# A change to a kernel

A Trainium2 kernel in Tile. Each change is traced through the code before it is run; then its result is given, and at the end why.

## The inputs

From the reference program:

~~~python
kernel_name = 'mk_flamingo_gated_d2_seqx_r4_c6ae40'
~~~

The reference program's inputs, by name, type and shape:

~~~text
x: float32 [16, 128, 512]
ctx_512: float32 [16, 128, 128]
g_xattn: float32 [2]
g_ffn: float32 [2]
L0_xattn_Wq: float32 [2048, 512]
L0_xattn_w_kc_q: float32 [16, 128, 384]
L0_xattn_w_kc_kv: float32 [16, 128, 128]
L0_xattn_W_qr: float32 [16, 384, 64]
L0_xattn_W_kr: float32 [16, 128, 64]
L0_xattn_Wo: float32 [512, 2048]
L0_ffn_Wr: float32 [512, 8]
L0_ffn_br: float32 [8]
L0_ffn_W1: float32 [512, 2048]
L0_ffn_b1: float32 [2048]
L0_ffn_W2: float32 [2048, 512]
L0_ffn_b2: float32 [512]
L0_ffn_A1: float32 [8, 16, 512]
L0_ffn_B1: float32 [8, 2048, 16]
L0_ffn_A2: float32 [8, 16, 2048]
L0_ffn_B2: float32 [8, 512, 16]
L1_xattn_Wq: float32 [512, 512]
L1_xattn_Wkv_expand: float32 [1024, 128]
L1_xattn_Wout: float32 [512, 512]
L1_ffn_U: float32 [8, 512, 64]
L1_ffn_V: float32 [8, 64, 512]
L1_ffn_W1: float32 [512, 512]
L1_ffn_b1: float32 [512]
L1_ffn_W2: float32 [512, 8]
L1_ffn_b2: float32 [8]
~~~

## The kernel

This version passes the check below. Parts that the changes do not touch are left out, as marked.

~~~python
from contextlib import ExitStack
import concourse.bass as bass
import concourse.tile as tile
from concourse import mybir
from concourse.bass import ts
from concourse.masks import make_causal_mask, make_identity
from concourse._compat import with_exitstack
F32 = mybir.dt.float32
AF = mybir.ActivationFunctionType
ALU = mybir.AluOpType
AX = mybir.AxisListType
PSUM = bass.MemoryType.PSUM
P = 128
NB = 16
D = 512
ND = D // P
GB = 4
NG = NB // GB
GT = GB * P
H = 16
NPAIR = H // 2
R = 64
QC = 3
FF = 2048
NF = FF // P
E = 8
ER = 16
# ... lines 28 to 33 stand in the diff
@with_exitstack
# ... lines 35 to 41 stand in the diff
    m_vT, m_uT, m_w1, m_b1, m_w2, m_b2,
    out,
):
    nc = tc.nc
    const = ctx.enter_context(tc.tile_pool(name="const", bufs=1))
    xp = ctx.enter_context(tc.tile_pool(name="xp", bufs=1))
    wp = ctx.enter_context(tc.tile_pool(name="wp", bufs=1))
    lnp = ctx.enter_context(tc.tile_pool(name="lnp", bufs=2))
    ps_mm = ctx.enter_context(tc.tile_pool(name="ps_mm", bufs=4, space=PSUM))
    ps_tr = ctx.enter_context(tc.tile_pool(name="ps_tr", bufs=2, space=PSUM))
    ps_acc = ctx.enter_context(tc.tile_pool(name="ps_acc", bufs=2, space=PSUM))
    def mm_tile(name):
        return ps_mm.tile([P, 512], F32, tag="mm", name=name)
    def tr_tile(name):
        return ps_tr.tile([P, 512], F32, tag="tr", name=name)
    def acc_tile(name):
        return ps_acc.tile([P, 512], F32, tag="acc", name=name)
    flip = [0]
    def evacuate(dst, src):
        flip[0] ^= 1
        if flip[0]:
            nc.vector.tensor_copy(dst, src)
        else:
            nc.scalar.copy(dst, src)
    ident = const.tile([P, P], F32, name="ident")
    make_identity(nc, ident)
    causal = const.tile([P, P], F32, name="causal")
    make_causal_mask(nc, causal, mask_val=MASKED)
    eps_t = const.tile([P, 1], F32, name="eps_t")
    nc.gpsimd.memset(eps_t, EPS)
    order = const.tile([P, E], F32, name="order")
    for e in range(E):
        nc.gpsimd.memset(order[:, e : e + 1], float(E - e))
    xt = []
    for b in range(NB):
        t = xp.tile([P, D], F32, tag=f"x{b}", name=f"x{b}")
        xt.append(t)
# ... lines 79 to 94 stand in the diff
        n = f"{layer}_{g}"
        xnT = lnp.tile([P, ND, GT], F32, tag="xnT", name=f"xnT_{n}", bufs=1)
        mv = lnp.tile([P, GB, 2], F32, tag="mv", name=f"mv_{n}")
        for i in range(GB):
            st = lnp.tile([P, 6], F32, tag="st", name=f"st_{n}_{i}")
            nc.vector.bn_stats(st, xt[g * GB + i])
            nc.vector.bn_aggr(mv[:, i, :], st)
        rstd = lnp.tile([P, GB], F32, tag="rstd", name=f"rstd_{n}")
        nc.scalar.activation(rstd, mv[:, :, 1], AF.Sqrt, bias=eps_t)
        nc.vector.reciprocal(rstd, rstd)
        for i in range(GB):
            xn = lnp.tile([P, D], F32, tag="xn", name=f"xn_{n}_{i}")
            nc.vector.tensor_scalar(
                xn, xt[g * GB + i], mv[:, i, 0:1], rstd[:, i : i + 1],
                ALU.subtract, ALU.mult,
            )
            tr = tr_tile(f"xtr_{n}_{i}")
            for c in range(ND):
                nc.tensor.transpose(tr[:, ts(c, P)], xn[:, ts(c, P)], ident)
            evacuate(xnT[:, :, ts(i, P)], tr.rearrange("p (c t) -> p c t", t=P))
        return xnT
    def residual(b, ps, gate):
        nc.vector.scalar_tensor_tensor(xt[b], ps, gate, xt[b], ALU.mult, ALU.add)
    def exp_normalised(small, src, dst, n):
        nmx = small.tile([P, 4], F32, tag="nmx", name=f"nmx_{n}")
        nc.vector.tensor_reduce(
            nmx, src.rearrange("p (i l) -> p i l", l=P), AX.X, ALU.max, negate=True
        )
        den = small.tile([P, 4], F32, tag="den", name=f"den_{n}")
        for i in range(4):
            nc.scalar.activation(
                dst[:, ts(i, P)], src[:, ts(i, P)], AF.Exp,
                bias=nmx[:, i : i + 1], accum_out=den[:, i : i + 1],
            )
        rden = small.tile([P, 4], F32, tag="rden", name=f"rden_{n}")
        nc.vector.reciprocal(rden, den)
        d3 = dst.rearrange("p (i l) -> p i l", l=P)
        nc.gpsimd.tensor_tensor(
# ... lines 133 to 138 stand in the diff
                out=kv, in_=kvc[g * GB : (g + 1) * GB].rearrange("b l d -> l b d")
            )
            return kv
        def rope(g, kv):
            kvr = ap.tile([P, GB, P], F32, tag="kvr", name=f"kvr_{g}", bufs=1)
            rot = ap.tile([P, GB, P], F32, tag="e", name=f"rot_{g}", bufs=3)
            half = P // 2
            cos_b = cos_sb.unsqueeze(1).to_broadcast([P, GB, P])
            nc.gpsimd.tensor_tensor(kvr, kv, cos_b, ALU.mult)
            for lo, hi in ((0, half), (half, 0)):
                nc.gpsimd.tensor_tensor(
                    rot[:, :, lo : lo + half], kv[:, :, hi : hi + half],
                    sin_sb[:, lo : lo + half].unsqueeze(1).to_broadcast([P, GB, half]),
                    ALU.mult,
                )
            nc.gpsimd.tensor_tensor(
                kvr[:, :, :half], kvr[:, :, :half], rot[:, :, :half], ALU.subtract
            )
            nc.gpsimd.tensor_tensor(
                kvr[:, :, half:], kvr[:, :, half:], rot[:, :, half:], ALU.add
            )
            tr = tr_tile(f"kvtr_{g}")
            for i in range(GB):
                nc.tensor.transpose(tr[:, ts(i, P)], kvr[:, i, :], ident)
            kvT = ap.tile([P, GT], F32, tag="kv", name=f"kvT_{g}", bufs=1)
            evacuate(kvT, tr)
            return kvr, kvT
        def key(g, p, kvT):
            k_ps = mm_tile(f"k_ps{g}_{p}")
            nc.tensor.matmul(k_ps, wkr_sb[:, ts(p, P)], kvT, start=True, stop=True)
            k_p = ap.tile([P, GT], F32, tag=f"k{p}", name=f"k_{g}_{p}", bufs=1)
            evacuate(k_p, k_ps)
            return k_p
        def query(g, p, xnT):
            q_ps = mm_tile(f"q_ps{g}_{p}")
            for c in range(ND):
                nc.tensor.matmul(
                    q_ps, fq[:, c, ts(p, P)], xnT[:, c, :],
                    start=(c == 0), stop=(c == ND - 1),
                )
            q_p = ap.tile([P, GT], F32, tag=f"q{p}", name=f"q_{g}_{p}", bufs=1)
            evacuate(q_p, q_ps)
# ... lines 181 to 183 left out
        with tc.tile_pool(name="fold", bufs=3, side="right") as fp:
            kv_0 = load_kv(0)
            for b in range(GB):
                nc.scalar.dma_start(out=xt[b], in_=x[b])
            loaded = []
            def load_pair(p):
                wq_p = fp.tile([P, 2, D], F32, tag="wq", name=f"wq_{p}")
                wcq_p = fp.tile([P, 2, QC, P], F32, tag="wcq", name=f"wcq_{p}")
                wqr_p = fp.tile([P, 2, QC, R], F32, tag="wqr", name=f"wqr_{p}")
                hs = slice(2 * p, 2 * p + 2)
                nc.sync.dma_start(
                    out=wcq_p, in_=wcqT[hs].rearrange("h (p c) k -> p h c k", c=QC)
                )
                nc.sync.dma_start(
                    out=wqr_p, in_=wqr[hs].rearrange("h (p c) r -> p h c r", c=QC)
# ... lines 199 to 203 left out
                loaded.append((wq_p, wcq_p, wqr_p))
            load_pair(0)
            nc.scalar.dma_start(out=cos_sb, in_=cos_t)
            nc.scalar.dma_start(out=sin_sb, in_=sin_t)
            nc.scalar.dma_start(out=wkr_sb, in_=wkr)
            nc.scalar.dma_start(out=gates[:, 0:2], in_=g_x.partition_broadcast(P))
            nc.scalar.dma_start(out=gates[:, 2:4], in_=g_f.partition_broadcast(P))
            nc.scalar.activation(gates, gates, AF.Tanh)
            def fold_first(p):
                _, wcq_p, wqr_p = loaded[p]
                m_sb = fp.tile([P, 2, R], F32, tag="m", name=f"m_{p}")
                for j in range(2):
                    m_ps = mm_tile(f"m_ps{p}_{j}")
# ... lines 217 to 221 left out
                    nc.vector.tensor_copy(m_sb[:, j, :], m_ps[:, ts(j, R)])
                return m_sb
            def fold_second(p, m_sb):
                wq_p = loaded[p][0]
                for j in range(2):
                    f_ps = mm_tile(f"f_ps{p}_{j}")
                    for c in range(ND):
                        nc.tensor.matmul(
                            f_ps[:, ts(c, P)], wq_p[:, j, ts(c, P)], m_sb,
                            start=True, stop=True,
                        )
                    nc.scalar.copy(
                        fq[:, :, ts(2 * p + j, R)],
                        f_ps.rearrange("p (c r) -> p c r", r=P)[:, :, ts(j, R)],
# ... lines 236 to 240 left out
            for p in range(NPAIR):
                m_now = m_next
                if p + 3 < NPAIR:
                    load_pair(p + 3)
                if p + 1 < NPAIR:
                    m_next = fold_first(p + 1)
                fold_second(p, m_now)
                k_0.append(key(0, p, kvT_0))
                if p == 0:
                    xnT_0 = layernorm_T("a0", 0)
                q_0.append(query(0, p, xnT_0))
            for p in range(NPAIR):
                wckv_p = fp.tile([P, 2, P], F32, tag="wckv", name=f"wckv_{p}", bufs=4)
                nc.sync.dma_start(
                    out=wckv_p, in_=wckv[2 * p : 2 * p + 2].rearrange("h k d -> k h d")
                )
                wo_p = fp.tile([P, 2, D], F32, tag="wo", name=f"wo_{p}", bufs=4)
                nc.sync.dma_start(
                    out=wo_p,
                    in_=woT[2 * p * P : (2 * p + 2) * P, :].rearrange("(h p) d -> p h d", p=P),
                )
                for j in range(2):
                    o_ps = mm_tile(f"o_ps{p}_{j}")
                    nc.tensor.matmul(
                        o_ps, wckv_p[:, j, :], wo_p[:, j, :], start=True, stop=True
                    )
# ... lines 267 to 273 stand in the diff
        nc.sync.dma_start(out=a1_sb, in_=f_a1T.rearrange("(c p) r -> p c r", p=P))
        b1_sb = wf.tile([P, FF], F32, name="b1_sb")
        nc.sync.dma_start(out=b1_sb, in_=f_b1T)
        a2_sb = wf.tile([P, NF, E * ER], F32, name="a2_sb")
        nc.sync.dma_start(out=a2_sb, in_=f_a2T.rearrange("(c p) r -> p c r", p=P))
        b2_sb = wf.tile([P, D], F32, name="b2_sb")
        nc.sync.dma_start(out=b2_sb, in_=f_b2T)
# ... lines 281 to 288 stand in the diff
            if g == 0:
                kvr, k_r, q_r = kvr_0, k_0, q_0
            else:
                kvr, kvT = rope(g, load_kv(g))
                xnT = layernorm_T("a0", g)
                k_r, q_r = [], []
                for p in range(NPAIR):
                    k_r.append(key(g, p, kvT))
                    q_r.append(query(g, p, xnT))
            def attend(i, hf):
                scores = [mm_tile(f"s_ps{g}_{i}_{hf}_{j}") for j in range(2)]
                for n in range(4):
                    p = 4 * hf + n
                    for j in range(2):
                        rows = slice(j * R, (j + 1) * R)
                        nc.tensor.matmul(
                            scores[j][:, ts(n, P)],
                            q_r[p][rows, ts(i, P)], k_r[p][rows, ts(i, P)],
                            start=True, stop=True,
                        )
                es = []
                for j in range(2):
                    n = f"{g}_{i}_{hf}_{j}"
                    e = ap.tile([P, 4 * P], F32, tag="e", name=f"e_{n}", bufs=3)
                    exp_normalised(sp, scores[j], e, f"a0_{n}")
                    es.append(e)
                return es
            def gather(i, hf, es):
                cx = []
                for j in range(2):
                    n = f"{g}_{i}_{hf}_{j}"
                    tr = tr_tile(f"etr_{n}")
                    for m in range(4):
                        nc.tensor.transpose(tr[:, ts(m, P)], es[j][:, ts(m, P)], ident)
                    eT = ap.tile([P, 4 * P], F32, tag="eT", name=f"eT_{n}")
                    evacuate(eT, tr)
                    c_ps = acc_tile(f"c_ps{n}")
                    nc.tensor.matmul(c_ps, kvr[:, i, :], eT, start=True, stop=True)
                    c_sb = ap.tile(
                        [P, 4 * P], F32, tag=f"c{hf}{j}", name=f"c_{n}", bufs=1
                    )
                    evacuate(c_sb, c_ps)
                    cx.append(c_sb)
                return cx
            steps = [(i, hf) for i in range(GB) for hf in range(2)]
            ahead, cx = attend(*steps[0]), {}
            for s, (i, hf) in enumerate(steps):
                now = ahead
                if s + 1 < len(steps):
                    ahead = attend(*steps[s + 1])
                cx[hf] = gather(i, hf, now)
                if hf == 0:
                    continue
                o_ps = mm_tile(f"y_ps{g}_{i}")
                for h in range(H):
                    nc.tensor.matmul(
                        o_ps, cx[h // 8][h % 2][:, ts(h % 8 // 2, P)], fo[:, h, :],
                        start=(h == 0), stop=(h == H - 1),
                    )
                residual(g * GB + i, o_ps, gate_x[0])
    w2_sb = wp.tile([P, NF, D], F32, tag="w32a", name="w2_sb")
    for s in range(2):
        rows = slice(s * FF // 2, (s + 1) * FF // 2)
        nc.sync.dma_start(
            out=w2_sb[:, s * NF // 2 : (s + 1) * NF // 2, :],
            in_=f_w2[rows].rearrange("(c p) d -> p c d", p=P),
        )
    aqo_sb = wp.tile([P, 2 * ND, D], F32, tag="w16", name="aqo_sb")
    nc.sync.dma_start(out=aqo_sb[:, :ND, :], in_=a_wqT.rearrange("(c p) d -> p c d", p=P))
    nc.sync.dma_start(out=aqo_sb[:, ND:, :], in_=a_woT.rearrange("(c p) d -> p c d", p=P))
    akv_sb = wp.tile([P, 2 * D], F32, tag="w4", name="akv_sb")
    nc.sync.dma_start(out=akv_sb, in_=a_wkvT)
    with tc.tile_pool(name="f0", bufs=1) as fp, tc.tile_pool(name="f0t", bufs=4) as tp, \
            tc.tile_pool(name="f0s", bufs=1) as sp:
        for g in range(NG):
            xnT = layernorm_T("f0", g)
            r_ps = mm_tile(f"r_ps{g}")
            for i in range(GB):
                for c in range(ND):
                    nc.tensor.matmul(
                        r_ps[:, ts(i, E)], xnT[:, c, ts(i, P)], wr_sb[:, c, :],
                        start=(c == 0), stop=(c == ND - 1),
                    )
            def small(name, w=E):
                shape = [P, GB, w] if w > 1 else [P, GB]
                return sp.tile(shape, F32, tag=name, name=f"{name}_{g}")
            def per_token(v):
                return v.unsqueeze(2).to_broadcast([P, GB, E])
            pr = small("pr")
            nc.vector.tensor_tensor(
                pr, r_ps[:, : GB * E].rearrange("p (i e) -> p i e", e=E),
                br_sb.unsqueeze(1).to_broadcast([P, GB, E]), ALU.add,
# ... lines 381 to 383 left out
            nc.vector.tensor_tensor(pr, pr, per_token(top), ALU.subtract)
            nc.scalar.activation(pr, pr, AF.Exp)
            tot = small("tot", 1)
            nc.vector.tensor_reduce(tot, pr, AX.X, ALU.add)
            nc.vector.reciprocal(tot, tot)
            nc.vector.tensor_tensor(pr, pr, per_token(tot), ALU.mult)
            w_k, sel_k = [], []
            for k in range(2):
# ... lines 392 to 395 left out
                nc.vector.tensor_tensor(
                    sel, sel, order.unsqueeze(1).to_broadcast([P, GB, E]), ALU.mult
# ... lines 398 to 401 left out
                if k == 0:
                    nc.vector.scalar_tensor_tensor(pr, sel, -4.0, pr, ALU.mult, ALU.add)
                w_k.append(w)
                sel_k.append(sel)
            wsum = small("wsum", 1)
            nc.vector.tensor_tensor(wsum, w_k[0], w_k[1], ALU.add)
            selT, wT = [], []
            for k in range(2):
                for what, dst in (("sel", selT), ("w", wT)):
                    wide = tp.tile([P, GB * E, ER], F32, tag="t", name=f"{what}x_{g}_{k}")
                    if what == "sel":
                        src = sel_k[k].rearrange("p i e -> p (i e)")
                        nc.gpsimd.tensor_copy(
                            wide, src.unsqueeze(2).to_broadcast([P, GB * E, ER])
                        )
                    else:
                        nc.gpsimd.tensor_copy(
                            wide.rearrange("p (i e) r -> p i (e r)", e=E),
                            w_k[k].unsqueeze(2).to_broadcast([P, GB, P]),
                        )
                    wide = wide.rearrange("p (i e) r -> p i (e r)", e=E)
                    tr = tr_tile(f"{what}tr_{g}_{k}")
                    for i in range(GB):
                        nc.tensor.transpose(tr[:, ts(i, P)], wide[:, i, :], ident)
                    t = fp.tile([P, GT], F32, tag=f"{what}T{k}", name=f"{what}T_{g}_{k}")
                    evacuate(t, tr)
                    dst.append(t)
            t_ps = mm_tile(f"t_ps{g}")
            for c in range(ND):
                nc.tensor.matmul(
                    t_ps, a1_sb[:, c, :], xnT[:, c, :], start=(c == 0), stop=(c == ND - 1)
                )
            t1 = []
            for k in range(2):
                t = fp.tile([P, GT], F32, tag=f"t1_{k}", name=f"t1_{g}_{k}")
                nc.vector.scalar_tensor_tensor(
                    t, t_ps, LORA_SCALE, selT[k], ALU.mult, ALU.mult
                )
                t1.append(t)
            t2_ps = [acc_tile(f"t2_ps{g}_{k}") for k in range(2)]
            mix = []
            def up(f):
                h_ps = mm_tile(f"h_ps{g}_{f}")
                for c in range(ND):
                    nc.tensor.matmul(
                        h_ps, w1_sb[:, c, ts(f, P)], xnT[:, c, :],
                        start=(c == 0), stop=(c == ND - 1),
                    )
                base = tp.tile([P, GT], F32, tag="t", name=f"base_{g}_{f}")
                nc.scalar.activation(
                    base, h_ps, AF.Identity, bias=bias1_sb[:, f : f + 1]
                )
                act = []
                for k in range(2):
                    l_ps = mm_tile(f"l_ps{g}_{f}_{k}")
                    nc.tensor.matmul(
                        l_ps, b1_sb[:, ts(f, P)], t1[k], start=True, stop=True
                    )
                    a = tp.tile([P, GT], F32, tag="t", name=f"a_{g}_{f}_{k}")
                    nc.vector.tensor_tensor(a, l_ps, base, ALU.add)
                    nc.scalar.activation(a, a, AF.Gelu_apprx_tanh)
                    nc.vector.tensor_tensor(a, a, wT[k], ALU.mult)
                    act.append(a)
                m = fp.tile([P, GT], F32, tag=f"mix{f}", name=f"mix_{g}_{f}")
                nc.gpsimd.tensor_tensor(m, act[0], act[1], ALU.add)
                mix.append(m)
# ... lines 468 to 471 left out
                        t2_ps[k], a2_sb[:, f, :], act[k],
                        start=(f == 0), stop=(f == NF - 1),
                    )
            for f in range(NF):
                adapt(f, up(f))
            t2 = []
            for k in range(2):
                t = tp.tile([P, GT], F32, tag="t", name=f"t2_{g}_{k}")
                nc.vector.scalar_tensor_tensor(
                    t, t2_ps[k], LORA_SCALE, selT[k], ALU.mult, ALU.mult
                )
                t2.append(t)
            nc.gpsimd.tensor_tensor(t2[0], t2[0], t2[1], ALU.add)
            for i in range(GB):
                y_ps = mm_tile(f"fy_ps{g}_{i}")
                for f in range(NF):
                    nc.tensor.matmul(
                        y_ps, mix[f][:, ts(i, P)], w2_sb[:, f, :],
                        start=(f == 0), stop=False,
                    )
                nc.tensor.matmul(
                    y_ps, t2[0][:, ts(i, P)], b2_sb, start=False, stop=True
                )
                y = tp.tile([P, D], F32, tag="t", name=f"fy_{g}_{i}")
                nc.vector.scalar_tensor_tensor(
# ... lines 497 to 659 stand in the diff
        np.float32(10000.0), np.arange(0, P, 2, dtype=np.float32) / np.float32(P)
    )
    freqs = np.arange(P, dtype=np.float32)[:, None] * inv.astype(np.float32)[None, :]
    sin = np.repeat(np.sin(freqs), 2, axis=-1).astype(np.float32)
    cos = np.repeat(np.cos(freqs), 2, axis=-1).astype(np.float32)
    return sin, cos
def kernel(**inputs):
    import numpy as np
    import concourse.bacc as bacc
    from concourse.bass_utils import run_bass_kernel_spmd as run
    a = {k: np.asarray(v) for k, v in inputs.items()}
    sin, cos = _rope_tables()
# ... lines 672 to 677 stand in the diff
        "wcqT": a["L0_xattn_w_kc_q"].transpose(0, 2, 1),
        "wqr": a["L0_xattn_W_qr"],
        "wckv": a["L0_xattn_w_kc_kv"],
        "woT": a["L0_xattn_Wo"].T,
        "wkr": a["L0_xattn_W_kr"].transpose(1, 0, 2).reshape(P, H * R),
        "sin_t": sin,
        "cos_t": cos,
        "f_wr": a["L0_ffn_Wr"],
        "f_br": a["L0_ffn_br"],
        "f_w1": a["L0_ffn_W1"],
        "f_b1": a["L0_ffn_b1"],
        "f_w2": a["L0_ffn_W2"],
        "f_b2": a["L0_ffn_b2"],
        "f_a1T": a["L0_ffn_A1"].reshape(E * ER, D).T,
        "f_b1T": a["L0_ffn_B1"].transpose(0, 2, 1).reshape(E * ER, FF),
        "f_a2T": a["L0_ffn_A2"].reshape(E * ER, FF).T,
        "f_b2T": a["L0_ffn_B2"].transpose(0, 2, 1).reshape(E * ER, D),
        "a_wqT": a["L1_xattn_Wq"].T,
        "a_wkvT": a["L1_xattn_Wkv_expand"].T,
        "a_woT": a["L1_xattn_Wout"].T,
        "m_vT": a["L1_ffn_V"].reshape(K2 * R2, D).T,
        "m_uT": a["L1_ffn_U"].transpose(0, 2, 1).reshape(K2 * R2, D),
        "m_w1": a["L1_ffn_W1"],
        "m_b1": a["L1_ffn_b1"],
        "m_w2": a["L1_ffn_W2"],
# ... lines 703 to 706 left out
    for name, v in arrays.items():
        v = np.ascontiguousarray(v)
        sent[f"in_{name}"] = v
        aps.append(
            nc.dram_tensor(
# ... lines 712 to 714 left out
    aps.append(nc.dram_tensor("out_0", (NB, P, D), F32, kind="ExternalOutput").ap())
# ... lines 716 to 719 left out
~~~

## The check

Each version is built for the chip and then run in the instruction-level simulator with its race detector on. The run must end, and the outputs must be finite and agree with the reference within bounds. A version can fail by a data race, a semaphore race, a deadlock, NaN or inf, wrong values, a read of memory that it has not written, or a refusal by the build. The simulator fills memory that was never written with NaN and refuses most reads of bytes that still belong to an earlier tile. Tile gives a tile its slot at its first write; tiles of one tag take their slots in the order in which the code first writes them, while other ready work may be reordered; a deadlock over slots is found when the kernel is built. The race detector takes semaphore waits and drains, with what follows from them, as order. Queue order serves between TensorE's matmuls and transposes, except in the row-tile case below; on another engine it does not order a compute instruction's write after an earlier compute instruction's read, whatever the distance. It also counts as data races, when nothing orders them, two engines on one PSUM bank and 32-partition quadrant, reads included; two matmuls from different row tiles of one tiling mode into one bank and quadrant; and two Pool instructions in which different Q7 cores both read or both write the same 16 partitions, the cores being counted from each operand's start partition. A wait on an engine's compute instruction covers its earlier compute instructions. Most reads of SBUF or PSUM bytes last written under another tensor's name are refused, padding included.

## Change 1, to the kernel above

~~~diff
--- before.py
+++ after.py
@@ -28,6 +28,9 @@
 LORA_SCALE = 2.0
 HD = 32
 K2 = 8
+BK = 32
+NK = P // BK
+AHEAD = 2
 R2 = 64
 EPS = 1e-5
 MASKED = -3.4028234663852886e38
@@ -35,7 +38,7 @@
 def kernel_body(
     ctx: ExitStack,
     tc: tile.TileContext,
-    x, kvc, g_x, g_f,
+    x, kvc, kvcT, g_x, g_f,
     wq, wcqT, wqr, wckv, woT, wkr, sin_t, cos_t,
     f_wr, f_br, f_w1, f_b1, f_w2, f_b2, f_a1T, f_b1T, f_a2T, f_b2T,
     a_wqT, a_wkvT, a_woT,
@@ -79,16 +82,14 @@
     gates = const.tile([P, 4], F32, name="gates")
     gate_x = [gates[:, i : i + 1] for i in range(2)]
     gate_f = [gates[:, 2 + i : 3 + i] for i in range(2)]
-    cos_sb = const.tile([P, P], F32, name="cos_sb")
-    sin_sb = const.tile([P, P], F32, name="sin_sb")
     wkr_sb = wp.tile([P, H * R], F32, tag="w4", name="wkr_sb")
     fq = wp.tile([P, ND, H * R], F32, tag="w16", name="fq")
     fo = wp.tile([P, H, D], F32, tag="w32a", name="fo")
     wr_sb = const.tile([P, ND, E], F32, name="wr_sb")
     br_sb = const.tile([P, E], F32, name="br_sb")
     bias1_sb = const.tile([P, NF], F32, name="bias1_sb")
-    bias2_sb = const.tile([P, D], F32, name="bias2_sb")
-    mw2_sb = const.tile([P, ND, K2], F32, name="mw2_sb")
+    mw2_sb = const.tile([P, ND, BK], F32, name="mw2_sb")
+    nc.gpsimd.memset(mw2_sb, 0.0)
     mb1_sb = const.tile([P, ND], F32, name="mb1_sb")
     mb2_sb = const.tile([P, K2], F32, name="mb2_sb")
     def layernorm_T(layer, g):
@@ -133,6 +134,8 @@
             d3, d3, rden.unsqueeze(2).to_broadcast([P, 4, P]), ALU.mult
         )
     with tc.tile_pool(name="a0", bufs=2) as ap, tc.tile_pool(name="a0s", bufs=3) as sp:
+        cos_sb = ap.tile([P, P], F32, name="cos_sb", bufs=1)
+        sin_sb = ap.tile([P, P], F32, name="sin_sb", bufs=1)
         def load_kv(g):
             kv = ap.tile([P, GB, P], F32, tag="kv", name=f"kv_{g}", bufs=1)
             nc.sync.dma_start(
@@ -267,7 +270,8 @@
                     evacuate(fo[:, 2 * p + j, :], o_ps)
         for b in range(GB, NB):
             nc.scalar.dma_start(out=xt[b], in_=x[b])
-        wf = ctx.enter_context(tc.tile_pool(name="wf", bufs=1, side="right"))
+        wf_pool = tc.tile_pool(name="wf", bufs=1, side="right")
+        wf = wf_pool.__enter__()
         w1_sb = wf.tile([P, ND, FF], F32, tag="w1_sb", name="w1_sb")
         nc.sync.dma_start(out=w1_sb, in_=f_w1.rearrange("(c p) f -> p c f", p=P))
         a1_sb = wf.tile([P, ND, E * ER], F32, name="a1_sb")
@@ -281,8 +285,9 @@
         nc.sync.dma_start(out=wr_sb, in_=f_wr.rearrange("(c p) e -> p c e", p=P))
         nc.sync.dma_start(out=br_sb, in_=f_br.partition_broadcast(P))
         nc.sync.dma_start(out=bias1_sb, in_=f_b1.rearrange("(c p) -> p c", p=P))
+        bias2_sb = wf.tile([P, D], F32, name="bias2_sb")
         nc.sync.dma_start(out=bias2_sb, in_=f_b2.partition_broadcast(P))
-        nc.sync.dma_start(out=mw2_sb, in_=m_w2.rearrange("(c p) e -> p c e", p=P))
+        nc.sync.dma_start(out=mw2_sb[:, :, :K2], in_=m_w2.rearrange("(c p) e -> p c e", p=P))
         nc.sync.dma_start(out=mb1_sb, in_=m_b1.rearrange("(c p) -> p c", p=P))
         nc.sync.dma_start(out=mb2_sb, in_=m_b2.partition_broadcast(P))
         for g in range(NG):
@@ -497,163 +502,283 @@
                     y, bias2_sb, wsum[:, i : i + 1], y_ps, ALU.mult, ALU.add
                 )
                 residual(g * GB + i, y, gate_f[0])
-    mw_sb = wf.tile([P, 3 * ND, D], F32, tag="w1_sb", name="mw_sb")
+    wf_pool.__exit__(None, None, None)
+    wm = ctx.enter_context(tc.tile_pool(name="wm", bufs=1, side="right"))
+    mw_sb = wm.tile([P, 3 * ND, D], F32, name="mw_sb")
     for i, w in enumerate((m_w1, m_vT, m_uT)):
         nc.sync.dma_start(
             out=mw_sb[:, i * ND : (i + 1) * ND, :], in_=w.rearrange("(c p) d -> p c d", p=P)
         )
-    with tc.tile_pool(name="a1", bufs=2) as ap, tc.tile_pool(name="a1s", bufs=3) as sp:
+    scratch = wp.tile([P, 4, H, P], F32, tag="w32a", name="scratch")
+    nc.gpsimd.memset(scratch[:, : AHEAD + 1], 0.0)
+    with tc.tile_pool(name="l1", bufs=2) as ap, tc.tile_pool(name="l1s", bufs=3) as sp, \
+            tc.tile_pool(name="l1d", bufs=2, space=bass.MemoryType.DRAM) as dp:
         scale = 1.0 / float(HD) ** 0.5
         causal_b = causal.unsqueeze(1).to_broadcast([P, 4, P])
-        for g in range(NG):
-            kv = ap.tile([P, GB, P], F32, tag="kv", name=f"kv1_{g}", bufs=1)
+        other = ap.tile([P, H, P], F32, tag="eb", name="other_blocks", bufs=1)
+        tokens = {}
+        def moments(layer, g):
+            mv = tokens.get((layer, g))
+            if mv is None:
+                mv = sp.tile([P, GB, 2], F32, tag=f"mv_{layer}", name=f"mv_{layer}_{g}")
+                tokens[layer, g] = mv
+                if layer == "a1":
+                    for i in range(GB):
+                        moment(layer, g, i)
+            return mv
+        def moment(layer, g, i):
+            st = lnp.tile([P, 6], F32, tag="st", name=f"st_{layer}_{g}_{i}")
+            nc.vector.bn_stats(st, xt[g * GB + i])
+            nc.vector.bn_aggr(moments(layer, g)[:, i, :], st)
+        def deviations(layer, g, mv):
+            rstd = sp.tile([P, GB], F32, tag=f"rstd_{layer}", name=f"rstd_{layer}_{g}")
+            nc.scalar.activation(rstd, mv[:, :, 1], AF.Sqrt, bias=eps_t)
+            nc.vector.reciprocal(rstd, rstd)
+            return rstd
+        def normal(layer, g, i, mv, rstd):
+            xn = lnp.tile([P, D], F32, tag="xn", name=f"xn_{layer}_{g}_{i}")
+            nc.vector.tensor_scalar(
+                xn, xt[g * GB + i], mv[:, i, 0:1], rstd[:, i : i + 1],
+                ALU.subtract, ALU.mult,
+            )
+            return xn
+        def layernorm_T_by_blocks(layer, g):
+            n = f"{layer}_{g}"
+            xb = ap.tile([P, ND, GB, P], F32, tag="xb", name=f"xb_{n}", bufs=1)
+            pool = ap if layer == "a1" else lnp
+            xnT = pool.tile([P, ND, GT], F32, tag="xnT", name=f"xnT_{n}", bufs=1)
+            mv = moments(layer, g)
+            rstd = deviations(layer, g, mv)
+            for i in range(GB):
+                xn = normal(layer, g, i, mv, rstd)
+                nc.vector.transpose(xb[:, :, i, :], xn.rearrange("p (c w) -> p c w", c=ND))
+            src = xb.rearrange("p c b (j t) -> p (c b) j t", t=BK)
+            dst = xnT.rearrange("p c (b t) -> p (c b) t", t=P)
+            for i in range(NK):
+                for j in range(NK):
+                    nc.sync.dma_start(
+                        out=dst[ts(j, BK), :, ts(i, BK)], in_=src[ts(i, BK), :, j, :]
+                    )
+            return xnT
+        kvT, xa, ks, qs = {}, {}, {}, {}
+        def prepare(g):
+            kvT[g] = ap.tile([P, GT], F32, tag="kvT", name=f"kv1T_{g}")
             nc.sync.dma_start(
-                out=kv, in_=kvc[g * GB : (g + 1) * GB].rearrange("b l d -> l b d")
-            )
-            tr = tr_tile(f"kv1tr_{g}")
-            for i in range(GB):
-                nc.tensor.transpose(tr[:, ts(i, P)], kv[:, i, :], ident)
-            kvT = ap.tile([P, GT], F32, tag="kvT", name=f"kv1T_{g}", bufs=1)
-            evacuate(kvT, tr)
-            ks = []
-            for c in range(ND):
-                k_ps = mm_tile(f"k1_ps{g}_{c}")
-                nc.tensor.matmul(k_ps, akv_sb[:, ts(c, P)], kvT, start=True, stop=True)
-                k_c = ap.tile([P, GT], F32, tag=f"k{c}", name=f"k1_{g}_{c}", bufs=1)
-                evacuate(k_c, k_ps)
-                ks.append(k_c)
-            xnT = layernorm_T("a1", g)
-            qs = []
-            for c in range(ND):
-                q_ps = mm_tile(f"q1_ps{g}_{c}")
-                for d in range(ND):
-                    nc.tensor.matmul(
-                        q_ps, aqo_sb[:, d, ts(c, P)], xnT[:, d, :],
-                        start=(d == 0), stop=(d == ND - 1),
-                    )
-                q_c = ap.tile([P, GT], F32, tag=f"q{c}", name=f"q1_{g}_{c}", bufs=1)
-                evacuate(q_c, q_ps)
-                qs.append(q_c)
-            def attend(i):
-                v_ps = acc_tile(f"v1_ps{g}_{i}")
-                nc.tensor.matmul(v_ps, kvT[:, ts(i, P)], akv_sb[:, D:], start=True, stop=True)
-                v = ap.tile([P, D], F32, tag="v", name=f"v1_{g}_{i}")
-                evacuate(v, v_ps)
-                scores = [mm_tile(f"s1_ps{g}_{i}_{j}") for j in range(4)]
-                for jp in range(2):
-                    for c in range(ND):
-                        for j in (2 * jp, 2 * jp + 1):
-                            rows = slice(j * HD, (j + 1) * HD)
-                            nc.tensor.matmul(
-                                scores[j][:, ts(c, P)],
-                                qs[c][rows, ts(i, P)], ks[c][rows, ts(i, P)],
-                                start=True, stop=True,
-                            )
-                es = []
-                for j in range(4):
-                    n = f"{g}_{i}_{j}"
-                    e = ap.tile([P, 4 * P], F32, tag="e", name=f"e1_{n}", bufs=8)
-                    nc.vector.scalar_tensor_tensor(
-                        e.rearrange("p (c l) -> p c l", l=P),
-                        scores[j].rearrange("p (c l) -> p c l", l=P),
-                        scale, causal_b, ALU.mult, ALU.add,
-                    )
-                    exp_normalised(sp, e, e, f"a1_{n}")
-                    es.append(e)
-                return v, es
-            def project(i, v, es):
-                eTs = []
-                for j in range(4):
-                    n = f"{g}_{i}_{j}"
-                    tr = tr_tile(f"e1tr_{n}")
-                    for c in range(ND):
-                        nc.tensor.transpose(tr[:, ts(c, P)], es[j][:, ts(c, P)], ident)
-                    eT = ap.tile([P, 4 * P], F32, tag=f"eT{j}", name=f"e1T_{n}", bufs=1)
-                    evacuate(eT, tr)
-                    eTs.append(eT)
-                o_ps = acc_tile(f"o1_ps{g}_{i}")
+                out=kvT[g].rearrange("d (b l) -> d b l", l=P),
+                in_=kvcT[:, g * GB : (g + 1) * GB, :],
+            )
+            xa[g] = layernorm_T_by_blocks("a1", g) if g else layernorm_T("a1", g)
+            ks[g], qs[g] = [], []
+        def keys(g, c):
+            k_ps = tr_tile(f"k1_ps{g}_{c}")
+            nc.tensor.matmul(k_ps, akv_sb[:, ts(c, P)], kvT[g], start=True, stop=True)
+            k_c = ap.tile([P, GT], F32, tag=f"k{c}", name=f"k1_{g}_{c}", bufs=1)
+            evacuate(k_c, k_ps)
+            ks[g].append(k_c)
+        def queries(g, c):
+            q_ps = tr_tile(f"q1_ps{g}_{c}")
+            for d in range(ND):
+                nc.tensor.matmul(
+                    q_ps, aqo_sb[:, d, ts(c, P)], xa[g][:, d, :],
+                    start=(d == 0), stop=(d == ND - 1),
+                )
+            q_c = ap.tile([P, GT], F32, tag=f"q{c}", name=f"q1_{g}_{c}")
+            evacuate(q_c, q_ps)
+            qs[g].append(q_c)
+        vs, eTs, oTs = {}, {}, {}
+        def score(b):
+            g, i = divmod(b, GB)
+            v_ps = tr_tile(f"v1_ps{b}")
+            nc.tensor.matmul(
+                v_ps, kvT[g][:, ts(i, P)], akv_sb[:, D:], start=True, stop=True
+            )
+            vs[b] = ap.tile([P, D], F32, tag="v", name=f"v1_{b}", bufs=AHEAD + 1)
+            nc.scalar.copy(vs[b], v_ps)
+            scores = [mm_tile(f"s1_ps{b}_{j}") for j in range(4)]
+            for jp in range(2):
                 for c in range(ND):
-                    for j in range(4):
-                        h = 4 * c + j
+                    for j in (2 * jp, 2 * jp + 1):
+                        rows = slice(j * HD, (j + 1) * HD)
                         nc.tensor.matmul(
-                            o_ps[j * HD : (j + 1) * HD, ts(c, P)],
-                            v[:, ts(h, HD)], eTs[j][:, ts(c, P)],
+                            scores[j][:, ts(c, P)],
+                            qs[g][c][rows, ts(i, P)], ks[g][c][rows, ts(i, P)],
                             start=True, stop=True,
                         )
-                oT = ap.tile([P, 4 * P], F32, tag="oT", name=f"o1T_{g}_{i}", bufs=1)
-                evacuate(oT, o_ps)
-                y_ps = acc_tile(f"y1_ps{g}_{i}")
-                for c in range(ND):
+            eb = scratch[:, AHEAD + 1] if b % 2 else other
+            eT = eTs[b] = scratch[:, b % (AHEAD + 1)]
+            for j in range(4):
+                e = ap.tile([P, 4 * P], F32, tag="e", name=f"e1_{b}_{j}", bufs=4)
+                nc.vector.scalar_tensor_tensor(
+                    e.rearrange("p (c l) -> p c l", l=P),
+                    scores[j].rearrange("p (c l) -> p c l", l=P),
+                    scale, causal_b, ALU.mult, ALU.add,
+                )
+                exp_normalised(sp, e, e, f"a1_{b}_{j}")
+                nc.vector.transpose(
+                    eb[:, 4 * j : 4 * j + 4, :], e.rearrange("p (c l) -> p c l", l=P)
+                )
+            for q in range(NK):
+                for k in range(q + 1):
+                    nc.sync.dma_start(
+                        out=eT[ts(k, BK), :, ts(q, BK)], in_=eb[ts(q, BK), :, ts(k, BK)]
+                    )
+        def values(b):
+            o_ps = acc_tile(f"o1_ps{b}")
+            for c in range(ND):
+                for j in range(4):
+                    h = 4 * c + j
                     nc.tensor.matmul(
-                        y_ps, oT[:, ts(c, P)], aqo_sb[:, ND + c, :],
-                        start=(c == 0), stop=(c == ND - 1),
-                    )
-                residual(g * GB + i, y_ps, gate_x[1])
-            ahead = attend(0)
-            for i in range(GB):
-                now, ahead = ahead, attend(i + 1) if i + 1 < GB else None
-                project(i, *now)
-    with tc.tile_pool(name="f1", bufs=2) as fp, tc.tile_pool(name="f1s", bufs=2) as sp:
-        for g in range(NG):
-            xnT = layernorm_T("f1", g)
-            hs = []
-            for c in range(ND):
-                h_ps = mm_tile(f"h1_ps{g}_{c}")
-                for d in range(ND):
-                    nc.tensor.matmul(
-                        h_ps, mw_sb[:, d, ts(c, P)], xnT[:, d, :],
-                        start=(d == 0), stop=(d == ND - 1),
-                    )
-                h_c = fp.tile([P, GT], F32, tag=f"h{c}", name=f"h1_{g}_{c}", bufs=1)
-                nc.scalar.activation(h_c, h_ps, AF.Relu, bias=mb1_sb[:, c : c + 1])
-                hs.append(h_c)
-            l_ps = acc_tile(f"l1_ps{g}")
+                        o_ps[j * HD : (j + 1) * HD, ts(c, P)],
+                        vs[b][:, ts(h, HD)], eTs[b][:, 4 * j + c, :],
+                        start=True, stop=True,
+                    )
+            oTs[b] = ap.tile([P, 4 * P], F32, tag="oT", name=f"o1T_{b}", bufs=1)
+            nc.scalar.copy(oTs[b], o_ps)
+        def project(b):
+            y_ps = acc_tile(f"y1_ps{b}")
+            for c in range(ND):
+                nc.tensor.matmul(
+                    y_ps, oTs[b][:, ts(c, P)], aqo_sb[:, ND + c, :],
+                    start=(c == 0), stop=(c == ND - 1),
+                )
+            residual(b, y_ps, gate_x[1])
+            moment("f1", b // GB, b % GB)
+        xf, hs, share, avT = {}, {}, {}, {}
+        ready = {"projected": 0, "ranked": GB}
+        def advance(what, n):
+            ready[what] += n
+            g = len(xf)
+            if g < NG and ready["projected"] >= GB * (g + 1) and ready["ranked"] >= GB * (g + 1):
+                hs[g], avT[g] = [], []
+                if g < NG - 1:
+                    xf[g] = layernorm_T_by_blocks("f1", g)
+                else:
+                    mv = moments("f1", g)
+                    last.extend((mv, deviations("f1", g, mv)))
+                    xf[g] = lnp.tile([P, ND, GT], F32, tag="xnT", name=f"xnT_f1_{g}", bufs=1)
+        last = []
+        def normalise_last(i):
+            g = NG - 1
+            xn = normal("f1", g, i, *last)
+            tr = tr_tile(f"xtr_f1_{g}_{i}")
+            for c in range(ND):
+                nc.tensor.transpose(tr[:, ts(c, P)], xn[:, ts(c, P)], ident)
+            evacuate(xf[g][:, :, ts(i, P)], tr.rearrange("p (c t) -> p c t", t=P))
+        def hidden(g, c):
+            h_ps = tr_tile(f"h1_ps{g}_{c}")
+            for d in range(ND):
+                nc.tensor.matmul(
+                    h_ps, mw_sb[:, d, ts(c, P)], xf[g][:, d, :],
+                    start=(d == 0), stop=(d == ND - 1),
+                )
+            h_c = ap.tile([P, GT], F32, tag=f"h{c}", name=f"h1_{g}_{c}", bufs=1)
+            nc.scalar.activation(h_c, h_ps, AF.Relu, bias=mb1_sb[:, c : c + 1])
+            hs[g].append(h_c)
+        def shares(g):
+            l_ps = tr_tile(f"l1_ps{g}")
             for i in range(GB):
                 for c in range(ND):
                     nc.tensor.matmul(
-                        l_ps[:, ts(i, K2)], hs[c][:, ts(i, P)], mw2_sb[:, c, :],
+                        l_ps[ts(i, BK), :P], mw2_sb[:, c, :], hs[g][c][:, ts(i, P)],
                         start=(c == 0), stop=(c == ND - 1),
                     )
-            al = sp.tile([P, GB, K2], F32, tag="al", name=f"al_{g}")
+            lt = sp.tile([P, NK, BK], F32, tag="lt", name=f"lt_{g}", bufs=1)
+            nc.vector.transpose(lt.rearrange("p n k -> p (n k)"), l_ps[:, :P])
+            al = lt[:, :, :K2]
             nc.vector.tensor_tensor(
-                al, l_ps[:, : GB * K2].rearrange("p (i k) -> p i k", k=K2),
-                mb2_sb.unsqueeze(1).to_broadcast([P, GB, K2]), ALU.add,
-            )
-            red = sp.tile([P, GB], F32, tag="red", name=f"red_{g}")
-            red_b = red.unsqueeze(2).to_broadcast([P, GB, K2])
+                al, al, mb2_sb.unsqueeze(1).to_broadcast([P, NK, K2]), ALU.add
+            )
+            red = sp.tile([P, NK], F32, tag="red", name=f"red_{g}")
+            red_b = red.unsqueeze(2).to_broadcast([P, NK, K2])
             nc.vector.tensor_reduce(red, al, AX.X, ALU.max)
             nc.vector.tensor_tensor(al, al, red_b, ALU.subtract)
             nc.scalar.activation(al, al, AF.Exp)
             nc.vector.tensor_reduce(red, al, AX.X, ALU.add)
             nc.vector.reciprocal(red, red)
             nc.vector.tensor_tensor(al, al, red_b, ALU.mult)
+            ls = sp.tile([P, P], F32, tag="ls", name=f"ls_{g}", bufs=1)
+            nc.vector.transpose(ls, lt.rearrange("p n k -> p (n k)"))
+            held = dp.tile([K2, GT], F32, tag="held", name=f"held_{g}")
             for i in range(GB):
-                b = g * GB + i
-                v_ps = mm_tile(f"vx_ps{b}")
-                for d in range(ND):
-                    nc.tensor.matmul(
-                        v_ps, xnT[:, d, ts(i, P)], mw_sb[:, ND + d, :],
-                        start=(d == 0), stop=(d == ND - 1),
-                    )
-                av = fp.tile([P, D], F32, tag="av", name=f"av_{b}")
-                nc.vector.tensor_tensor(
-                    av.rearrange("p (k r) -> p k r", r=R2),
-                    v_ps.rearrange("p (k r) -> p k r", r=R2),
-                    al[:, i, :].unsqueeze(2).to_broadcast([P, K2, R2]), ALU.mult,
-                )
-                tr = tr_tile(f"avtr_{b}")
-                for c in range(ND):
-                    nc.tensor.transpose(tr[:, ts(c, P)], av[:, ts(c, P)], ident)
-                avT = fp.tile([P, D], F32, tag="avT", name=f"avT_{b}")
-                evacuate(avT, tr)
-                y_ps = acc_tile(f"my_ps{b}")
-                for c in range(ND):
-                    nc.tensor.matmul(
-                        y_ps, avT[:, ts(c, P)], mw_sb[:, 2 * ND + c, :],
-                        start=(c == 0), stop=(c == ND - 1),
-                    )
-                residual(b, y_ps, gate_f[1])
-                nc.sync.dma_start(out=out[b], in_=xt[b])
+                nc.sync.dma_start(out=held[:, ts(i, P)], in_=ls[i * BK : i * BK + K2, :])
+            share[g] = ap.tile([P, ND, GT], F32, tag="share", name=f"share_{g}", bufs=1)
+            pairs = held.rearrange("(c j) t -> j c t", j=2)
+            for j in range(2):
+                nc.sync.dma_start(
+                    out=share[g][ts(j, R2)], in_=pairs[j].partition_broadcast(R2)
+                )
+        def ranks(g, c):
+            v_ps = tr_tile(f"vx_ps{g}_{c}")
+            for d in range(ND):
+                nc.tensor.matmul(
+                    v_ps, mw_sb[:, ND + d, ts(c, P)], xf[g][:, d, :],
+                    start=(d == 0), stop=(d == ND - 1),
+                )
+            a = share[g][:, c, :]
+            nc.vector.tensor_tensor(a, v_ps, a, ALU.mult)
+            avT[g].append(a)
+            advance("ranked", 1)
+        def mixture(g, i):
+            y_ps = acc_tile(f"my_ps{g}_{i}")
+            for c in range(ND):
+                nc.tensor.matmul(
+                    y_ps, avT[g][c][:, ts(i, P)], mw_sb[:, 2 * ND + c, :],
+                    start=(c == 0), stop=(c == ND - 1),
+                )
+            b = g * GB + i
+            residual(b, y_ps, gate_f[1])
+            nc.sync.dma_start(out=out[b], in_=xt[b])
+            if g == NG - 2:
+                normalise_last(i)
+        def prepare_units(g):
+            yield 0, lambda: prepare(g)
+            for c in range(ND):
+                yield 4, lambda c=c: queries(g, c)
+        def ffn_units(g):
+            for c in range(ND):
+                yield 4, lambda c=c: hidden(g, c)
+            yield 1, lambda: shares(g)
+            for c in range(ND):
+                yield 4, lambda c=c: ranks(g, c)
+            for i in range(GB):
+                yield 4, lambda i=i: mixture(g, i)
+        fill = []
+        for g in range(1, NG):
+            fill += [(-1, n, u) for n, u in prepare_units(g)]
+            if g >= 2:
+                f = g - 2
+                fill += [(GB * f + GB + AHEAD, n, u) for n, u in ffn_units(f)]
+        units = list(ffn_units(NG - 2))
+        fill += [(NB + AHEAD - 4, n, u) for n, u in units[:-GB]]
+        fill += [(NB + AHEAD, n, u) for n, u in units[-GB:]]
+        def take(step, matmuls):
+            while fill and matmuls > 0 and fill[0][0] <= step:
+                _, n, unit = fill.pop(0)
+                unit()
+                matmuls -= n
+        with tc.manual_schedule(engines={mybir.EngineType.PE}):
+            for _, unit in prepare_units(0):
+                unit()
+            for c in range(ND):
+                keys(0, c)
+            for s in range(NB + AHEAD):
+                b = s - AHEAD
+                if s < NB:
+                    score(s)
+                if s < NB - 1 and s % GB == GB - 1:
+                    for c in range(ND):
+                        keys(s // GB + 1, c)
+                take(s, 4)
+                if b >= 0:
+                    values(b)
+                take(s, 4)
+                if b >= 0:
+                    project(b)
+                    advance("projected", 1)
+                take(s, 5)
+            take(NB + AHEAD, 1000)
+            for _, unit in ffn_units(NG - 1):
+                unit()
 def _rope_tables():
     import numpy as np
     inv = np.float32(1.0) / np.power(
@@ -672,6 +797,7 @@
     arrays = {
         "x": a["x"],
         "kvc": a["ctx_512"],
+        "kvcT": a["ctx_512"].transpose(2, 0, 1),
         "g_x": a["g_xattn"],
         "g_f": a["g_ffn"],
         "wq": a["L0_xattn_Wq"],
~~~

### Trace

1. Hunks, in diff order.
 - Constants `BK = 32`, `NK = 4`, `AHEAD = 2`, and a new input `kvcT`.
 - `cos_sb`, `sin_sb` move into pool `a0`; `bias2_sb` moves into `wf`.
 - `mw2_sb` becomes [128,4,32], memset to zero, with its DMA into `[:, :, :K2]`.
 - `wf` is closed by hand after f0; `wm` holds `mw_sb`.
 - `scratch` [128,4,16,128] takes tag "w32a".
 - Layer 1 is rewritten as units: block transposes with DMAs, a DRAM tile `held`, tags kvT, xb, xnT, k, q, v, e, oT, h, share. PSUM tags are mm (4), tr (2) and acc (2).
 - The PE order is fixed by `tc.manual_schedule(engines={mybir.EngineType.PE})`, with a `fill` list drained by `take`.

2. `mw2_sb`: the Pool memset covers all 32 columns and the DMA then overwrites eight of them. Both are accesses to one tile, so Tile orders them. Padding columns hold zeros under the same name, so the matmul in `shares` reads written bytes.

3. `wf_pool.__exit__` comes after the last `residual` of f0, and `bias2_sb` is last read just before. `mw_sb` then takes the right side. `cos_sb` and `sin_sb` are read only by `rope`, inside the `a0` block. No stale reader remains.

4. Space in layer 1, small tiles counted at 32 bytes.
 - const: 3·512 + 128 + 64 + 6·32 = 1920. xp 32768. wp 4096+16384+32768 = 53248. lnp 8192+4096+192 = 12480. wm 24576. Together 124992.
 - l1: eb, xb, xnT, the k's, e, h's and share are 7·8192 = 57344; kvT 4096; q 4 tags × 2 × 2048 = 16384; v 6144; oT 2048. Together 86016.
 - l1s: 8 small tags × 3 × 32 = 768, plus lt and ls at 1024, gives 1792.
 - The total is 212800 bytes. The Trainium skill's SBUF page gives about 208 KiB usable. It fits narrowly on this count, if 32-byte rounding holds; there is no room for a third q buffer.

5. Is `layernorm_T_by_blocks` right? `nc.vector.transpose` gives xb[32a+r, c, i, 32j+s] = xn[32a+s, 128c+32j+r]; the vector-engine page of the Trainium skill confirms 32×32 blocks. The DMA `dst[ts(j, BK), :, ts(i, BK)]` from `src[ts(i, BK), :, j, :]` puts feature 32j+r, token 32i+s in place. All 16 (i, j) pairs cover xnT. Values agree.

6. Attention blocks: eb[32q+r, h, 32k+s] holds e[query 32q+s, key 32k+r], and `eT[ts(k, BK), :, ts(q, BK)]` receives it for k ≤ q. Blocks with k > q are causally zero; they keep the zeros of `nc.gpsimd.memset(scratch[:, : AHEAD + 1], 0.0)`, because b % 3 uses slots 0 to 2 only. Slot 3 serves as `eb` for odd b and is written in full (j = 0..3) before the DMAs. The head index 4j+c in `values` matches. No unwritten read here.

7. `shares`: the outputs of i = 0..3 lie in quadrants 0..3 of one bank, so the `start` of one group leaves the others alone, as each clears only its own quadrant. lt[32i+t, n, k] holds token 32n+t of block i. After the second transpose, `ls[i * BK : i * BK + K2, :]` is k by token. `pairs[j]` puts k = 2c+j on partitions 64j..64j+63, which is the (k r) order of m_vT. Agreement holds.

8. Now the PE order. `fill` begins with prepare_units(1), five units of costs 0,4,4,4,4, then prepare_units(2), the same, both with threshold -1. The FFN of f = 0 has threshold 6.
 - s = 0: `score(0)`; `take(0,4)` runs prepare(1) and queries(1,0); the second `take(0,4)` runs queries(1,1); `take(0,5)` runs queries(1,2) and, with 1 left, queries(1,3).
 - s = 1: `score(1)`; `take(1,4)` runs prepare(2) and queries(2,0); the next runs queries(2,1); `take(1,5)` runs queries(2,2) and queries(2,3).
 - s = 2: `score(2)`, and so on.

9. Are there slots for queries(2, c) at s = 1? `q_c = ap.tile([P, GT], F32, tag=f"q{c}", name=f"q1_{g}_{c}")` has no `bufs`, so it takes the pool's 2. Tag q0 holds q1_0_0 and q1_1_0, and q1_2_0 needs the slot of q1_0_0. That tile is read by `qs[g][c][rows, ts(i, P)]` for b = 0..3, so it is released only after the matmuls of `score(2)` and `score(3)`, at s = 2 and 3. The evacuation of q1_ps2_0 therefore waits for PE work that comes later.

10. Does PE get past it? `q_ps = tr_tile(...)` uses ps_tr with 2 banks. q1_ps2_0 and q1_ps2_1 take both and neither can be evacuated: tags q0 and q1 are both full. queries(2,2) then needs a third tr bank for its first matmul, which needs the evacuation of q1_ps2_0, which needs q1_0_0 released, which needs `score(3)`, which lies behind queries(2,2) in the PE order. That is a closed cycle.

11. Could something else break the cycle? The other tr users only add demand: `score(2)` itself starts with `tr_tile(f"v1_ps{b}")`, behind q1_ps2_2 in the same tag. The evacuations on Vector and Scalar may be reordered against other ready work, but they lack a destination slot. A reordered PE would escape by running the score matmuls first; `manual_schedule` names PE, and its printed use is to keep the written order, though its body is not shown.

12. Other waits on that step: kvT also has two buffers, so the kvT_2 load waits for `score(3)`; its only near reader is keys(2, c) after score(7), so that alone is harmless. xnT and xb of g = 2 wait only for the g = 1 queries, already issued. `keys(g+1)` follows score(4g+3), so k with one buffer is in order.

13. Weighing: the arithmetic, zero blocks and layouts close, and the space closes narrowly. The slot cycle of steps 8 to 10 is certain under a fixed PE order and shows while the kernel is built, before any value is computed. The forecast is a deadlock over slots: q tags with two buffers, asked for a third group while the first is still to be read by score(2) and score(3).

Verdict before the run: it deadlocks (chance of passing: 12 in 100).

### Result

The version deadlocked.

~~~text
DeadlockException: Deadlock detected!
Tile kv1T_2_5901 (needed by I-5902, InstDMACopy from kernel.py::566) is waiting for a slot of tag 'kvT' of pool 'l1' (bufs=2); all of that tag's slots are held by kv1T_0_5558, kv1T_1_5739.
Tile q1_2_0_5954 (needed by I-5955, InstTensorCopy from kernel.py::66) is waiting for a slot of tag 'q0' of pool 'l1' (bufs=2); all of that tag's slots are held by q1_0_0_5614, q1_1_0_5792.
Tile q1_ps2_2_5963 (needed by I-5964, InstMatmult from kernel.py::581) is waiting for a slot of tag 'tr' of pool 'ps_tr' (bufs=2); all of that tag's slots are held by q1_ps2_0_5949, q1_ps2_1_5956.
Tile q1_2_1_5961 (needed by I-5962, InstTensorCopy from kernel.py::68) is waiting for a slot of tag 'q1' of pool 'l1' (bufs=2); all of that tag's slots are held by q1_0_1_5621, q1_1_1_5799.
If the tiles on a line above must be live at the same time, raise bufs= for their tag or give some of them another tag.
  line 842, in kernel: with tile.TileContext(nc) as tc:
~~~

## Trying a fix

Steps 8 to 10 of the trace found it: `q1_2_0`, `q1_2_1` and `kv1T_2` want slots of groups 0 and 1, and `q1_ps2_2` finds both `tr` banks held. The -1 threshold admits this; each group needs one that waits for the last score of group g-2.

~~~diff
--- before.py
+++ after.py
@@ -745,5 +745,5 @@
         fill = []
         for g in range(1, NG):
-            fill += [(-1, n, u) for n, u in prepare_units(g)]
+            fill += [(GB * (g - 1) - 1, n, u) for n, u in prepare_units(g)]
             if g >= 2:
                 f = g - 2
~~~

Thresholds become -1, 3 and 7, so group 2 is prepared at step 3, after `score(3)` and `keys(1, c)`. Group 3 follows the first FFN at step 9, before `keys(3, c)` at step 11. No buffer is added, so the space total of 212800 bytes stands. Thin space and faults in the new DMA block transposes, never yet simulated, remain the risk; the counted slot orders close. Chance of passing: 77 in 100.

The patched version passed the check.

The run confirms that holding group 2 back to step 3 closes the slot cycle. Only that threshold alters the order: group 1 keeps -1, and the 7 of group 3 never binds, because the first FFN stands ahead of it in `fill` and ends at step 8 with or without the patch. So not each group needed a new threshold. The run also shows that the rest of layer 1, which the deadlock had kept from the simulator, passes too; the patched version was not run on a chip. The patch cures the fault without an added buffer. It gives up the early layer norm and block transposes of group 2, which now come at s = 3 instead of s = 1.

## Why change 1 failed

The rule comes from the code and the message: a slot comes free only after its tile's last use, here its last reader. Where an engine's order is fixed and that reader is on it, the reader has to stand before the first instruction of that engine that cannot run until the slot is free. Here that instruction is the first matmul of `queries(2, 2)`: the two `tr` banks still let `queries(2, 0)` and `queries(2, 1)` run.

Before the change the loop over g kept this by itself: each group's queries were written after the last `project` of the group before it, and no PE order was imposed by `manual_schedule`.

On a chip. The build stops while the instructions are being ordered, so no program exists and nothing reaches a chip.

The trace in hindsight. Steps 8 to 10 decided it: the take counts, the two q buffers and the two `tr` banks recount exactly. The space sum of step 4 also recounts to 212800 bytes, and the patched version was built within the space.

Step 12 is false in "xnT and xb of g = 2 wait only for the g = 1 queries": `xb` is read by the block DMAs through `src`, so its slot waits for those; only `xnT` waits for the queries. Its kvT remark holds: no link of the cycle needs that wait.

Step 11 guessed that "A reordered PE would escape"; no run tested it. It also rested on the unseen body of `manual_schedule`; the deadlock fits a kept order without printing it. The patched version leaves `manual_schedule` in place and passes.

To carry over. Where work for a later group is issued early in a fixed engine order, count its output tag's buffers, and the PSUM banks that can hold results in the meantime, against the last reader of the oldest group. Check that this reader stands before the point in that order where those banks run out.
